# A change to a kernel

A Trainium2 kernel in raw Bass. Each change is traced through the code before it is run; then its result is given, and at the end why.

## The inputs

From the reference program:

~~~python
kernel_name = 'mk_gps_d2_gnn_r8_3b41a7'
~~~

The reference program's inputs, by name, type and shape:

~~~text
x: float32 [1250, 512]
src: int32 [20000]
dst: int32 [20000]
L0_gnn_W_self: float32 [512, 512]
L0_gnn_W_neigh: float32 [512, 512]
L0_gnn_bias: float32 [512]
L0_gnn_gamma: float32 [512]
L0_gnn_beta: float32 [512]
L0_mix_W_v: float32 [512, 512]
L0_mix_W_theta: float32 [512, 512]
L0_ffn_Wq: float32 [512, 1024]
L0_ffn_bq: float32 [1024]
L0_ffn_keys: float32 [8, 2, 256, 64]
L0_ffn_w_down: float32 [65536, 512]
L0_ffn_w_up: float32 [65536, 512]
L1_gnn_W_qkv: float32 [1536, 512]
L1_gnn_b_qkv: float32 [1536]
L1_gnn_W_ff: float32 [512, 512]
L1_gnn_b_ff: float32 [512]
L1_mix_w_qkv: float32 [1536, 512]
L1_mix_w_out: float32 [512, 512]
L1_mix_b_out: float32 [512]
L1_ffn_gw1: float32 [512, 256]
L1_ffn_gb1: float32 [256]
L1_ffn_gw2: float32 [256, 8]
L1_ffn_gb2: float32 [8]
L1_ffn_we1: float32 [8, 512, 1024]
L1_ffn_be1: float32 [8, 1024]
L1_ffn_we2: float32 [8, 1024, 512]
L1_ffn_be2: float32 [8, 512]
~~~

## The kernel

This version passes the check below. Parts that the changes do not touch are left out, as marked.

~~~python
from contextlib import ExitStack
import concourse.bass as bass
from concourse import mybir
F32 = mybir.dt.float32
F32R = mybir.dt.float32r
BF16 = mybir.dt.bfloat16
F16 = mybir.dt.float16
I32 = mybir.dt.int32
U32 = mybir.dt.uint32
U16 = mybir.dt.uint16
ALU = mybir.AluOpType
ACT = mybir.ActivationFunctionType
AX = mybir.AxisListType.X
P = 128
N = 1250
NT = -(-N // P)
NP = NT * P
TAIL = N - (NT - 1) * P
D = 512
KC = D // P
E = 20000
EPAIR = 250
EC = EPAIR // 2
NG = E // EPAIR
HEADS = 8
NKEYS = 256
TOPK = 8
EXP = 8
HID = 1024
HC = HID // P
SPLIT = 4
EPS = 1e-5
NEG = -1e30
CHUNKS = [(0, 512), (512, 512), (1024, 256)]
class Core:
    def __init__(self, nc, ctx, ins, out):
        self.nc, self.ctx, self.ins, self.out = nc, ctx, ins, out
        self.x = ctx.enter_context(nc.sbuf_tensor("x_rows", [P, NT, D], F32))
        self.xnT = ctx.enter_context(nc.sbuf_tensor("xnT", [P, KC, NP], F32))
        self.ident = ctx.enter_context(nc.sbuf_tensor("ident", [P, P], F32))
        self.shares = nc.dram_tensor("edge_shares", (NT, P, NT, P), F32, kind="Internal").ap()
        self.qk_parts = nc.dram_tensor("qk_parts", (2 * HEADS, 2, D // HEADS, NP), F32, kind="Internal").ap()
# ... lines 43 to 50 stand in the diff
        self.live.append(self.nc.alloc_semaphore(name=name))
        return self.live[-1]
    def end_stage(self):
        self.nc.clear_and_free_semaphores(self.live)
        self.live, self.passed = [], None
        self.nc.all_engine_barrier()
class RowStats:
    def __init__(self, c, st, tag):
        sb = lambda n, s: st.enter_context(c.nc.sbuf_tensor(tag + n, s, F32))
        self.c, self.stats, self.mv, self.rstd = c, sb("stats", [P, NT, 6]), sb("mv", [P, NT, 2]), sb("rstd", [P, NT])
        self.root = sb("root", [P, NT])
        self.s_mv, self.s_root = c.sem(tag + "moments"), c.sem(tag + "root")
    def moments(self, dve, part):
# ... lines 64 to 71 left out
        dve.wait_ge(self.s_root, part + 1)
        dve.reciprocal(self.rstd[:, lo:hi], self.root[:, lo:hi])
        dve.drain()
    def roots(self, act):
        for part, (lo, hi) in enumerate(((0, SPLIT), (SPLIT, NT))):
            act.wait_ge(self.s_mv, part + 1)
# ... lines 78 to 81 left out
def wait_alone(c, eng, sem, value):
    eng.wait_ge(sem, value)
    if c.passed is None:
        c.stage += 1
        c.passed = c.sem(f"passed{c.stage}")
    eng.sem_inc(c.passed, 1)
def column(t):
    return bass.ds(t * P, P)
def stage_prepare(c, keep, ahead):
    nc, ins = c.nc, c.ins
    neigh, kv = keep
    ws, keys, bias, gamma = ahead
    with ExitStack() as st:
        sb = lambda n, s, d=F32: st.enter_context(nc.sbuf_tensor(n, s, d))
        ps = lambda n, s: st.enter_context(nc.psum_tensor(n, s, F32))
        wv, wth, wn = sb("wv", [P, KC, D]), sb("wth", [P, KC, D]), sb("wn", [P, KC, D])
        rows, beta = sb("rows", [P, 2, D]), sb("beta", [P, D])
# ... lines 99 to 104 left out
        shifted = sb("shifted", [EC, 2, 2 * NG])
# ... lines 106 to 109 left out
        node_i, node_id = sb("node_i", [P, NP], I32), sb("node_id", [P, NP], F16)
        zero = sb("zero", [P, D], BF16)
        hot_dst, hot_src = sb("hot_dst", [EC, 2, 4, P], BF16), sb("hot_src", [EC, 2, 4, NP], BF16)
        cnt16, share, shareT = sb("cnt16", [P, 2, NP], U16), sb("share", [P, NP]), sb("shareT", [P, NT, P])
        deg, rdeg = sb("deg", [P, 2]), sb("rdeg", [P, 2])
        psB, psT = ps("psB", [P, 6, D]), ps("psT", [P, 2, D])
# ... lines 116 to 119 left out
        s = {n: c.sem("p_" + n) for n in names}
        block = st.enter_context(nc.Block())
# ... lines 122 to 124 left out
        def _(sp):
            sp.dma_start(edge_i[:, 0, :], ins["src"].rearrange("(g e) -> g e", g=NG)).then_inc(s["edges_in"], 16)
            sp.dma_start(edge_i[:, 1, :], ins["dst"].rearrange("(g e) -> g e", g=NG)).then_inc(s["edges_in"], 16)
            for name, lo, hi in (("x0", 0, SPLIT), ("x", SPLIT, NT - 1)):
                sp.dma_start(c.x[:, lo:hi, :], ins["x"][lo * P:hi * P, :].rearrange("(t p) d -> p t d", p=P)).then_inc(s[name], 16)
            sp.wait_ge(s["tail"], 1)
            sp.dma_start(c.x[0:TAIL, NT - 1, :], ins["x"][(NT - 1) * P:N, :]).then_inc(s["x"], 16)
            for w, name in ((wv, "W_vT"), (wth, "W_thetaT"), (wn, "W_neighT")):
                sp.dma_start(w[:, :, :], ins[name].rearrange("(k p) n -> p k n", p=P)).then_inc(s["w"], 16)
            sp.dma_start(beta[:, :], ins["beta"].partition_broadcast(P)).then_inc(s["w"], 16)
            sp.dma_start(ws[:, :, :], ins["W_selfT"].rearrange("(k p) n -> p k n", p=P)).then_inc(s["ahead"], 16)
            for dst, name in ((bias, "bias"), (gamma, "gamma")):
                sp.dma_start(dst[:, :], ins[name].partition_broadcast(P)).then_inc(s["ahead"], 16)
            for i in range(2):
                sp.dma_start(keys[64 * i:64 * i + 64, :, :], ins["keysT"][i]).then_inc(s["ahead"], 16)
            with sp.Fori(0, NT // 2) as j:
                for b in range(2):
                    t = j * 2 + b
                    sp.wait_ge(s["cnt_out"], j * 2 + (b + 1))
                    sp.dma_start(c.counts[bass.ds(t, 1), :, :].rearrange("a p n -> p (a n)"), cnt16[:, b, :]).then_inc(s[f"stored{b}"], 16)
                    wait_alone(c, sp, s["turned_out"], j * 6 + (3 * b + 3))
                    sp.dma_start(c.shares[bass.ds(t, 1), :, :, :].rearrange("u p a n -> p (u a) n"), shareT[:, :, :]).then_inc(s["kept"], 16)
            for b in range(2):
                sp.wait_ge(s[f"stored{b}"], 8 * NT)
            sp.wait_ge(s["kept"], 16 * NT)
            sp.wait_ge(s["ahead"], 80)
        @block.gpsimd
        def _(pool):
            pool.memset(c.x[96:P, NT - 1, :], 0.0).then_inc(s["tail"], 1)
            pool.wait_ge(s["tail"], 1)
            pool.memset(c.ident[:, :], 0.0).then_inc(s["id0"], 1)
            pool.wait_ge(s["id0"], 1)
            pool.affine_select(out=c.ident[:, :], in_=c.ident[:, :], compare_op=ALU.not_equal, fill=1.0,
                               base=0, pattern=[[-1, P]], channel_multiplier=1).then_inc(s["id"], 1)
            pool.memset(ones[:, :], 1.0).then_inc(s["ones"], 1)
            pool.memset(zero[:, :], 0.0).then_inc(s["zero"], 1)
            pool.iota(group_i[:, :], pattern=[[1, NG]], base=0, channel_multiplier=0).then_inc(s["const"], 1)
            pool.iota(tile_i[:, :], pattern=[[P, NT]], base=0, channel_multiplier=0).then_inc(s["const"], 1)
            pool.iota(node_i[:, :], pattern=[[1, NP]], base=0, channel_multiplier=0).then_inc(s["const"], 1)
            pool.wait_ge(s["const"], 3)
            pool.tensor_copy(group_id[:, :], group_i[:, :]).then_inc(s["const"], 1)
            pool.tensor_copy(tile_lo[:, :], tile_i[:, :]).then_inc(s["const"], 1)
            pool.tensor_copy(node_id[:, :], node_i[:, :]).then_inc(s["const"], 1)
        @block.vector
        def _(dve):
# ... lines 170 to 233 left out
            def one_hots(t, b):
                first = dve.value_load(bounds[0:1, bass.ds(t, 1)], min_val=0, max_val=NG - 1)
                many = dve.value_load(bounds[0:1, bass.ds(t + NT, 1)], min_val=1, max_val=NG // 2)
                before = dve.snap(done[b])
# ... lines 238 to 240 left out
                with dve.Fori(0, many) as i:
                    for j in range(4):
                        at = bass.ds(first + i * 2 + j // 2, 1)
# ... lines 244 to 262 left out
        def _(act):
# ... lines 264 to 279 left out
            def turned(t):
# ... lines 281 to 313 left out
        def _(pe):
# ... lines 315 to 372 left out
            def count(t, b):
                many = pe.value_load(bounds[0:1, bass.ds(t + NT, 1)], min_val=1, max_val=NG // 2)
                before = pe.snap(done[b])
# ... lines 376 to 413 left out
RING = 16
STEPS = HEADS // 2
PRODUCTS = 2 * KC + NT
def stage_layer0(c, keep, ahead):
    nc, ins = c.nc, c.ins
    neigh, kv = keep
    ws, keys, bias, gamma = ahead
    with ExitStack() as st:
        sb = lambda n, s, d=F32: st.enter_context(nc.sbuf_tensor("m_" + n, s, d))
        ps = lambda n, s: st.enter_context(nc.psum_tensor("m_" + n, s, F32))
        ring = sb("ring", [P, RING, 2 * D])
        wq, bq = sb("wq", [P, KC, HEADS * P]), sb("bq", [P, HEADS])
        share, h_sum = sb("share", [P, NT, P]), sb("h_sum", [P, D])
# ... lines 427 to 432 left out
        top, top_at = sb("top", [P, 2, 2, TOPK]), sb("top_at", [P, 2, 2, TOPK], U32)
# ... lines 434 to 438 left out
        lowest, expo, total = sb("lowest", [P, HEADS]), sb("expo", [P, HEADS, TOPK]), sb("total", [P, HEADS])
        inner, part, rtotal = sb("inner", [P, 2, TOPK]), sb("part", [P, 2, TOPK]), sb("rtotal", [P, 2])
# ... lines 441 to 445 left out
        block = st.enter_context(nc.Block())
        last_pair = NT * STEPS - 1
        @block.sync
        def _(sp):
            sp.dma_start(share[:, :, :], c.shares[0].rearrange("p a n -> p a n")).then_inc(s["share_in"], 16)
            sp.dma_start(wq[:, :, :], ins["Wq"].rearrange("(k p) n -> p k n", p=P)).then_inc(s["w"], 16)
            sp.dma_start(bq[:, :], ins["bqT"]).then_inc(s["w"], 16)
            for t in range(1, NT):
                sp.wait_ge(s["layer"], t)
                sp.dma_start(share[:, :, :], c.shares[t].rearrange("p a n -> p a n")).then_inc(s["share_in"], 16)
        @block.gpsimd
        def _(pool):
            pool.iota(number_i[:, :], pattern=[[1, TOPK]], base=0, channel_multiplier=0).then_inc(s["number0"], 1)
            pool.wait_ge(s["number0"], 1)
            pool.tensor_copy(number[:, :], number_i[:, :]).then_inc(s["number"], 1)
            for t in range(NT):
                for h in range(HEADS):
                    if h % 2 == 0:
                        pool.wait_ge(s["found"], t * STEPS + h // 2 + 1)
                    for k in range(TOPK):
                        nth = (t * HEADS + h) * TOPK + k
                        slot = nth % RING
                        if nth >= RING:
                            pool.wait_ge(s["slot_free"], nth - RING + 1)
                        pool.indirect_dma_start(ring[:, slot, :], None, ins["table"],
                                                bass.IndirectOffsetOnAxis(rows_at[:, h, k:k + 1], 0)).then_inc(s_land[slot], 16)
# ... lines 472 to 515 left out
        def use(dve, t, h):
            b = h % 2
            for k in range(TOPK):
                nth = (t * HEADS + h) * TOPK + k
                slot = nth % RING
# ... lines 521 to 720 left out
        sb = lambda n, s: st.enter_context(c.nc.sbuf_tensor(n, s, F32))
        keep = sb("neigh", [P, NT, D]), sb("kv", [P, KC, D])
        ahead = sb("ws", [P, KC, D]), sb("keys", [P, HEADS, NKEYS]), sb("bias", [P, D]), sb("gamma", [P, D])
# ... lines 724 to 727 left out
PAIRS = HEADS // 2
def chunked(w):
    return w.rearrange("(k p) n -> p k n", p=P)
def transposed_norm(c, tag, ahead):
    nc = c.nc
    with ExitStack() as st:
        norm = RowStats(c, st, tag)
        rows = st.enter_context(nc.sbuf_tensor(tag + "rows", [P, 2, D], F32))
        psT = st.enter_context(nc.psum_tensor(tag + "psT", [P, 2, D], F32))
        s_rows, s_tr, s_out, s_ahead = (c.sem(tag + n) for n in ("rows_ready", "turned", "stored", "ahead"))
        block = st.enter_context(nc.Block())
        @block.sync
        def _(sp):
            for dst, src in ahead:
                sp.dma_start(dst, src).then_inc(s_ahead, 16)
            sp.wait_ge(s_ahead, 16 * len(ahead))
        @block.vector
        def _(dve):
            norm.moments(dve, 0)
            for b in range(2):
                norm.normalise(dve, b, rows[:, b, :]).then_inc(s_rows, 1)
            norm.moments(dve, 1)
            with dve.Fori(1, NT // 2) as j:
                for b in range(2):
                    dve.wait_ge(s_tr, j * 2 + b)
                    norm.normalise(dve, j * 2 + b, rows[:, b, :]).then_inc(s_rows, 1)
        @block.tensor
        def _(pe):
            pe.sem_inc(s_tr, 1)
            pe.sem_inc(s_out, 1)
            with pe.Fori(0, NT // 2) as j:
                for b in range(2):
                    pe.wait_ge(s_rows, j * 2 + (b + 1))
                    pe.wait_ge(s_out, j * 2 + b)
                    for k in range(KC):
                        mm = pe.transpose(psT[:, b, k * P:(k + 1) * P], rows[:, b, k * P:(k + 1) * P], c.ident[:, :])
                    mm.then_inc(s_tr, 1)
        @block.scalar
        def _(act):
            norm.roots(act)
            with act.Fori(0, NT // 2) as j:
                for b in range(2):
                    wait_alone(c, act, s_tr, j * 2 + (b + 2))
                    act.activation(c.xnT[:, :, column(j * 2 + b)], psT[:, b, :].rearrange("p (k n) -> p k n", k=KC),
                                   ACT.Copy).then_inc(s_out, 1)
def stage_token_mix(c, mix, weights, ahead):
    nc, ins = c.nc, c.ins
    with ExitStack() as st:
        sb = lambda n, s, d=F32: st.enter_context(nc.sbuf_tensor("t_" + n, s, d))
        ps = lambda n, s: st.enter_context(nc.psum_tensor("t_" + n, s, F32))
# ... lines 778 to 788 left out
        block = st.enter_context(nc.Block())
        @block.sync
        def _(sp):
            for dst, src in ahead:
                sp.dma_start(dst, src).then_inc(s["ahead"], 16)
            sp.wait_ge(s["ahead"], 16 * len(ahead))
        @block.gpsimd
        def _(pool):
            pool.memset(kq[:, :, :], 0.0).then_inc(s["kq0"], 1)
            pool.memset(kT[:, :, N:NP], 0.0).then_inc(s["pad"], 1)
# ... lines 799 to 914 left out
def stage_projections(c, v, w, mix):
    nc, ins = c.nc, c.ins
    with ExitStack() as st:
        sb = lambda n, s, d=F32: st.enter_context(nc.sbuf_tensor("p3_" + n, s, d))
        ps = lambda n, s: st.enter_context(nc.psum_tensor("p3_" + n, s, F32))
# ... lines 920 to 926 left out
        block = st.enter_context(nc.Block())
# ... lines 928 to 954 left out
        def _(pool):
            pool.memset(tiny[:, :], 1e-30).then_inc(s["tiny"], 1)
# ... lines 957 to 980 left out
        def _(act):
# ... lines 982 to 988 left out
            for i in range(2 * PAIRS):
# ... lines 990 to 992 left out
                bias, scale = (bq8[:, i:i + 1], 64 ** -0.5) if i < PAIRS else (bqk[:, i:i + 1], 1.0)
                act.activation(full[:, i % 2, :], psP[:, i % 2, :, :].rearrange("p a n -> p (a n)")[:, 0:NP], ACT.Identity,
                               bias=bias, scale=scale).then_inc(s["full"], 1)
# ... lines 996 to 999 left out
        def _(dve):
# ... lines 1001 to 1019 left out
            for t in range(NT):
# ... lines 1021 to 1023 left out
                rows = v_row[:, t % 2, :].rearrange("p (h d) -> p h d", h=HEADS)
# ... lines 1025 to 1032 left out
def stage_edge_attention(c, v, msg, ahead):
    nc = c.nc
    with ExitStack() as st:
        sb = lambda n, s, d=F32: st.enter_context(nc.sbuf_tensor("a_" + n, s, d))
        ps = lambda n, s: st.enter_context(nc.psum_tensor("a_" + n, s, F32))
# ... lines 1038 to 1041 left out
        both, fold = sb("both", [P, 2, P]), sb("fold", [P, 64])
# ... lines 1043 to 1046 left out
        block = st.enter_context(nc.Block())
        def unit(n):
            at, i = n // 4, n % 4
# ... lines 1050 to 1072 left out
        def _(pool):
            pool.memset(prob[:, :, N:NP], 0.0).then_inc(s["pad"], 1)
            for n in range(UNITS):
                m, t, h = unit(n)
                if n >= 4:
                    pool.wait_ge(s["score"], n - 3)
                pool.dma_start(q[:, n % 4, :].bitcast(F32),
                               c.qk_parts[2 * m + h, :, :, :].rearrange("a p n -> (a p) n")[:, t * P:(t + 1) * P]).then_inc(s[f"q{n % 4}"], 16)
# ... lines 1081 to 1220 left out
def stage_join(c, msg, weights, ahead):
    nc = c.nc
    with ExitStack() as st:
        sb = lambda n, s, d=F32: st.enter_context(nc.sbuf_tensor("j_" + n, s, d))
        ps = lambda n, s: st.enter_context(nc.psum_tensor("j_" + n, s, F32))
        wff, bff, bout = weights
        mT, y, rows = sb("mT", [P, 2, KC, P]), sb("y", [P, 2, D]), sb("rows", [P, 2, D])
        stats, mv, var, root, rstd = sb("stats", [P, NT, 6]), sb("mv", [P, NT, 2]), sb("var", [P, NT]), sb("root", [P, NT]), sb("rstd", [P, NT])
        psT, psO, psN = ps("psT", [P, 2, D]), ps("psO", [P, 2, D]), ps("psN", [P, 2, D])
        s = {n: c.sem("j_" + n) for n in ("turned", "mT", "out", "sum_out", "var", "root", "rows", "norm_turned", "norm_out",
                                          "saved0", "saved1", "ahead")}
        block = st.enter_context(nc.Block())
        @block.sync
        def _(sp):
            for dst, src in ahead:
                sp.dma_start(dst, src).then_inc(s["ahead"], 16)
            for t in range(NT):
                sp.wait_ge(s["rows"], t + 1)
                sp.dma_start(c.norm_rows[t * P:(t + 1) * P, :], rows[:, t % 2, :]).then_inc(s[f"saved{t % 2}"], 16)
            for b in range(2):
                sp.wait_ge(s[f"saved{b}"], 16 * (NT // 2))
            sp.wait_ge(s["ahead"], 16 * len(ahead))
        @block.scalar
        def _(act):
            for t in range(NT + 2):
                if t < NT:
                    act.wait_ge(s["turned"], t + 1)
                    if t >= 2:
                        act.wait_ge(s["out"], t - 1)
                    act.activation(mT[:, t % 2, :, :], psT[:, t % 2, :].rearrange("p (k n) -> p k n", k=KC), ACT.Copy).then_inc(s["mT"], 1)
                if 1 <= t <= NT:
                    act.wait_ge(s["var"], t)
                    act.activation(root[:, t - 1:t], var[:, t - 1:t], ACT.Sqrt).then_inc(s["root"], 1)
                if t >= 2:
                    act.wait_ge(s["norm_turned"], t - 1)
                    act.activation(c.xnT[:, :, (t - 2) * P:(t - 1) * P], psN[:, t % 2, :].rearrange("p (k n) -> p k n", k=KC),
                                   ACT.Copy).then_inc(s["norm_out"], 1)
        @block.tensor
        def _(pe):
            def turn(t):
# ... lines 1261 to 1264 left out
                mm.then_inc(s["turned"], 1)
            turn(0)
            for t in range(NT + 2):
# ... lines 1268 to 1276 left out
                if t >= 2:
                    pe.wait_ge(s["rows"], t - 1)
# ... lines 1279 to 1284 left out
        def _(dve):
            dve.tensor_tensor(bff[:, :], bff[:, :], bout[:, :], ALU.add)
            dve.drain()
            for t in range(NT + 1):
# ... lines 1289 to 1299 left out
                if t >= 1:
# ... lines 1301 to 1307 left out
                    dve.tensor_scalar(rows[:, u % 2, :], c.x[:, u, :], mv[:, u, 0:1], rstd[:, u:u + 1],
                                      ALU.subtract, ALU.mult).then_inc(s["rows"], 1)
def stage_attention(c, ahead):
    ins = c.ins
    with ExitStack() as st:
        sb = lambda n, s: st.enter_context(c.nc.sbuf_tensor(n, s, F32))
# ... lines 1314 to 1327 left out
            c.end_stage()
        msg, join = sb("msg", [P, PAIRS * NT, P]), (sb("wff", [P, KC, D]), sb("bff", [P, D]), sb("bout", [P, D]))
        stage_edge_attention(c, heads, msg, [(join[0][:, :, :], chunked(ins["W_ffT"])), (join[1][:, :], ins["b_ff"].partition_broadcast(P)),
                                             (join[2][:, :], ins["b_out"].partition_broadcast(P))])
        c.end_stage()
        stage_join(c, msg, join, ahead)
        c.end_stage()
CHOICES = 2
BLOCKS = (CHOICES * N + EXP * (P - 1)) // P
FEWEST = -(-CHOICES * N // P)
def rows_of(t):
# ... lines 1339 to 1407 stand in the diff
                for i, (a, n) in enumerate(CHUNKS):
                    u = 3 * m + i
                    if u >= 2:
                        pe.wait_ge(s["relu"], u - 1)
                    for k in range(KC):
                        mm = pe.matmul(psG[:, u % 2, 0:n], gw1[:, k, m * P:(m + 1) * P], c.xnT[:, k, a:a + n],
                                       start=k == 0, stop=k == KC - 1)
                    mm.then_inc(s["hidden"], 1)
            pe.wait_ge(s["relu"], 6)
            for t in range(NT):
                for m in range(2):
                    mm = pe.matmul(psL[:, 0, t, :], gT[:, m, t * P:(t + 1) * P], gw2[:, m, :], start=m == 0, stop=m == 1)
            mm.then_inc(s["logits"], 1)
            pe.wait_ge(s["tri"], 1)
# ... lines 1422 to 1436 stand in the diff
                for i, (a, n) in enumerate(CHUNKS):
                    u = 3 * m + i
                    act.wait_ge(s["hidden"], u + 1)
                    act.activation(gT[:, m, a:a + n], psG[:, u % 2, 0:n], ACT.Relu, bias=gb1[:, m:m + 1]).then_inc(s["relu"], 1)
            act.wait_ge(s["shifted"], 1)
# ... lines 1442 to 1450 stand in the diff
            dve.tensor_tensor(logit[:, :, :], psL[:, 0, :, :], gb2[:, :].unsqueeze(1).to_broadcast([P, NT, EXP]), ALU.add)
            dve.drain()
            dve.tensor_reduce(peak[:, :], logit[:, :, :], AX, ALU.max)
            dve.drain()
            dve.tensor_tensor(logit[:, :, :], logit[:, :, :], wide(peak[:, :]), ALU.subtract).then_inc(s["shifted"], 1)
            dve.wait_ge(s["exp"], 1)
            dve.tensor_reduce(total[:, :], expo[:, :, :], AX, ALU.add)
            dve.drain()
            dve.reciprocal(peak[:, :], total[:, :])
            dve.drain()
            dve.tensor_tensor(gate[:, :, :], expo[:, :, :], wide(peak[:, :]), ALU.mult)
            dve.drain()
# ... lines 1463 to 1494 stand in the diff
                dve.drain()
            dve.tensor_scalar(filled_f[:, :], before[:, NT, :], float(P - 1), None, ALU.add)
            dve.drain()
            dve.tensor_copy(filled[:, :], filled_f[:, :])
            dve.drain()
            dve.tensor_scalar(filled[:, :], filled[:, :], 7, None, ALU.arith_shift_right)
            dve.drain()
            dve.tensor_copy(blocks[:, :], filled[:, :])
# ... lines 1503 to 1513 stand in the diff
            dve.tensor_tensor(rank[:, :, :], rank[:, :, :], base[:, :].unsqueeze(1).to_broadcast([P, NT, EXP]), ALU.add)
            dve.drain()
# ... lines 1516 to 1539 stand in the diff
            return eng.value_load(block_count[0:1, bass.ds(e, 1)], min_val=1, max_val=BLOCKS)
        def total_of(eng):
            return eng.value_load(first_block[0:1, EXP:EXP + 1], min_val=FEWEST, max_val=BLOCKS)
        @block.sync
        def _(sp):
            def load(e, b):
# ... lines 1546 to 1569 stand in the diff
            with pool.Fori(0, total - 1) as n:
# ... lines 1571 to 1578 stand in the diff
                pe.wait_ge(s["rows"], n * 16 + 16)
                for k in range(KC):
                    mm = pe.transpose(psT[:, k * P:(k + 1) * P], rows[:, k * P:(k + 1) * P], c.ident[:, :])
                mm.then_inc(s["turned"], 1)
            turn(0)
            with pe.Fori(0, EXP // 2) as i:
                for b in range(2):
                    first, many = first_of(pe, i * 2 + b), count_of(pe, i * 2 + b)
                    wait_alone(c, pe, s[f"w{b}"], i * 32 + 32)
                    with pe.Fori(0, many) as j:
                        n = first + j
                        pe.wait_ge(s["rowsT"], n + 1)
                        pe.wait_ge(s["gelu"], n * HC)
                        for m in range(HC):
                            for k in range(KC):
                                mm = pe.matmul(psU[:, m, :], w1[:, b, k, m * P:(m + 1) * P], rowsT[:, k, :],
                                               start=k == 0, stop=k == KC - 1)
# ... lines 1596 to 1602 stand in the diff
                            mm = pe.matmul(psY[:, :], hT[:, m, :], w2[:, b, m, :], start=m == 0, stop=m == HC - 1)
                        mm.then_inc(s["down"], 1)
        @block.scalar
        def _(act):
            with act.Fori(0, EXP) as e:
                first, many = first_of(act, e), count_of(act, e)
                with act.Fori(0, many) as j:
                    n = first + j
                    wait_alone(c, act, s["down"], n)
                    for m in range(HC):
                        if m % (HC // 2) == 0:
                            wait_alone(c, act, s["hidden" if m else "up"], n + 1)
                        act.activation(hT[:, m, :], psU[:, m, :], ACT.Gelu,
# ... lines 1616 to 1688 stand in the diff
        c = Core(nc, ctx, ins, out)
        layer0(c)
        gate, loads = gate_weights(c, ctx)
        stage_attention(c, loads)
        stage_experts(c, gate)
def host_layout(a):
    import numpy as np
    def cc(v):
        return np.ascontiguousarray(v)
    def T(v):
# ... lines 1699 to 1715 left out
def kernel(**inputs):
# ... lines 1717 to 1720 left out
    ins = {name: nc.dram_tensor("in_" + name, a.shape, mybir.dt.from_np(a.dtype), kind="ExternalInput").ap()
# ... lines 1722 to 1725 left out
~~~

## The check

Each version is built for the chip and then run in the instruction-level simulator with its race detector on. The run must end, and the outputs must be finite and agree with the reference within bounds. A version can fail by a data race, a semaphore race, a deadlock, NaN or inf, wrong values, a read of memory that it has not written, or a refusal by the build. The simulator fills memory that was never written with NaN and refuses most reads of bytes that still belong to an earlier tile. The race detector takes semaphore waits and drains, with what follows from them, as order. Queue order serves between TensorE's matmuls and transposes, except in the row-tile case below; on another engine it does not order a compute instruction's write after an earlier compute instruction's read, whatever the distance. It also counts as data races, when nothing orders them, two engines on one PSUM bank and 32-partition quadrant, reads included; two matmuls from different row tiles of one tiling mode into one bank and quadrant; and two Pool instructions in which different Q7 cores both read or both write the same 16 partitions, the cores being counted from each operand's start partition. A wait on an engine's compute instruction covers its earlier compute instructions. Most reads of SBUF or PSUM bytes last written under another tensor's name are refused, padding included.

## Change 1, to the kernel above

~~~diff
--- before.py
+++ after.py
@@ -43,8 +43,7 @@
         self.log_counts = nc.dram_tensor("edge_log_counts", (NT, P, NP), F32, kind="Internal").ap()
         self.counts = nc.dram_tensor("edge_counts", (NT, P, NP), U16, kind="Internal").ap()
         self.norm_rows = nc.dram_tensor("norm_rows", (NP, D), F32, kind="Internal").ap()
-        self.slot_list = nc.dram_tensor("slot_list", (BLOCKS * P, 1), U32, kind="Internal").ap()
-        self.slot_rows = nc.dram_tensor("slot_rows", (BLOCKS * P, D), F32, kind="Internal").ap()
+        self.sum_rows = nc.dram_tensor("sum_rows", (NP + BLOCKS * P, D), F32, kind="Internal").ap()
         self.live = []
         self.stage, self.passed = 0, None
     def sem(self, name):
@@ -1339,69 +1338,61 @@
     return P if t < NT - 1 else TAIL
 def stage_gate(c, route, weights, ahead):
     nc, ins = c.nc, c.ins
-    share, slot_of, slots, first_block, block_count = route
+    gather_at, scatter_at, slot_share, first_block, block_count = route
     with ExitStack() as st:
         sb = lambda n, s, d=F32: st.enter_context(nc.sbuf_tensor("r_" + n, s, d))
         ps = lambda n, s: st.enter_context(nc.psum_tensor("r_" + n, s, F32))
-        gw1, gw2, gb1, gb2, be2 = weights
+        gw1, gw2, gb1, gb2 = weights
         gT = sb("gT", [P, 2, NP])
         logit, expo, gate = sb("logit", [P, NT, EXP]), sb("expo", [P, NT, EXP]), sb("gate", [P, NT, EXP])
         peak, total, top, top_at = sb("peak", [P, NT]), sb("total", [P, NT]), sb("top", [P, NT, 8]), sb("top_at", [P, NT, 8], U32)
         at, expert_i, expert = sb("at", [P, NT, 8]), sb("expert_i", [P, EXP], I32), sb("expert", [P, EXP])
         gap, second, first, hit = sb("gap", [P, NT]), sb("second", [P, NT]), sb("first", [P, NT]), sb("hit", [P, 2, NT, EXP])
-        part, comb = sb("part", [P, 2, NT, EXP]), sb("comb", [P, NT, EXP])
+        share, part = sb("share", [P, CHOICES, NT]), sb("part", [P, 2, NT, EXP])
         member, below, ones = sb("member", [P, NT, EXP]), sb("below", [P, P]), sb("ones", [P, P])
         rank, tally, before = sb("rank", [P, NT, EXP]), sb("tally", [P, NT, EXP]), sb("before", [P, NT + 1, EXP])
         filled_f, filled, blocks = sb("filled_f", [P, EXP]), sb("filled", [P, EXP], I32), sb("blocks", [P, EXP])
         start, base = sb("start", [P, EXP + 1]), sb("base", [P, EXP])
-        slot_f = sb("slot_f", [P, 2, NT])
-        blank = sb("blank", [P, D])
-        row_id, spare = sb("row_id", [P, NT], U32), sb("spare", [P, BLOCKS], U32)
-        combT = sb("combT", [EXP, NT, P])
-        psG, psL, psC, psB = ps("psG", [P, 2, D]), ps("psL", [P, 3, NT, EXP]), ps("psC", [EXP, 3, D]), ps("psB", [P, 2, D])
-        s = {n: c.sem("r_" + n) for n in ("iota", "expert", "hidden", "relu", "logits", "shifted", "exp", "gap", "exp2", "comb",
-                                          "turned", "combT", "bias", "x", "tri", "both", "member", "ranked", "slot", "list0",
-                                          "listed", "slots", "blank", "blanked", "ahead")}
+        slot_f, slot_of = sb("slot_f", [P, CHOICES * NT]), sb("slot_of", [P, CHOICES * NT], U32)
+        slot_row, slot_block = sb("slot_row", [P, CHOICES * NT], U32), sb("slot_block", [P, CHOICES * NT], U32)
+        place_i, place = sb("place_i", [P, P], I32), sb("place", [P, P])
+        node_i, node = sb("node_i", [P, NT], I32), sb("node", [P, NT])
+        spare_i, spare = sb("spare_i", [P, BLOCKS + 1], I32), sb("spare", [P, BLOCKS + 1])
+        row_hot, block_hot = sb("row_hot", [P, CHOICES * NT, P]), sb("block_hot", [P, CHOICES * NT, BLOCKS + 1])
+        value = sb("value", [P, 2, CHOICES * NT, BLOCKS + 1])
+        found, empty = sb("found", [P, BLOCKS + 1]), sb("empty", [P, BLOCKS + 1])
+        psG, psL, psN = ps("psG", [P, 2, D]), ps("psL", [P, 3, NT, EXP]), ps("psN", [P, 2, BLOCKS + 1])
+        s = {n: c.sem("r_" + n) for n in ("iota", "floats", "hidden", "relu", "logits", "shifted", "exp", "gap", "exp2", "tri", "both",
+                                          "member", "ranked", "rows", "values", "slots", "kept", "ahead")}
         block = st.enter_context(nc.Block())
         def wide(ap):
             return ap.unsqueeze(2).to_broadcast([P, NT, EXP])
         @block.sync
         def _(sp):
-            sp.wait_ge(s["iota"], 7)
-            sp.dma_start(c.slot_list.rearrange("(p b) a -> p (b a)", p=P), spare[:, :]).then_inc(s["list0"], 16)
-            sp.wait_ge(s["blank"], 1)
             for dst, src in ahead:
                 sp.dma_start(dst, src).then_inc(s["ahead"], 16)
-            for i in range(FEWEST, BLOCKS):
-                sp.dma_start(c.slot_rows[i * P:(i + 1) * P, :], blank[:, :]).then_inc(s["blanked"], 16)
-            sp.wait_ge(s["blanked"], 16 * (BLOCKS - FEWEST))
-            sp.wait_ge(s["listed"], 16 * CHOICES * NT)
-            sp.dma_start(slots[:, 0:BLOCKS], c.slot_list.rearrange("(b p) a -> p (b a)", p=P), allow_slow_non_contiguous=True).then_inc(s["slots"], 16)
-            sp.wait_ge(s["slots"], 16)
+            for t in range(NT):
+                sp.dma_start(c.sum_rows[t * P:(t + 1) * P, :], c.x[:, t, :]).then_inc(s["kept"], 16)
+            sp.wait_ge(s["kept"], 16 * NT)
             sp.wait_ge(s["ahead"], 16 * len(ahead))
         @block.gpsimd
         def _(pool):
             pool.iota(expert_i[:, :], pattern=[[1, EXP]], base=0, channel_multiplier=0).then_inc(s["iota"], 1)
-            pool.iota(row_id[:, :], pattern=[[P, NT]], base=0, channel_multiplier=1).then_inc(s["iota"], 1)
-            pool.iota(spare[:, :], pattern=[[0, BLOCKS]], base=NP - 1, channel_multiplier=0).then_inc(s["iota"], 1)
+            pool.iota(place_i[:, :], pattern=[[1, P]], base=0, channel_multiplier=0).then_inc(s["iota"], 1)
+            pool.iota(node_i[:, :], pattern=[[P, NT]], base=1 - NP, channel_multiplier=1).then_inc(s["iota"], 1)
+            pool.iota(spare_i[:, :], pattern=[[P, BLOCKS + 1]], base=1, channel_multiplier=1).then_inc(s["iota"], 1)
             pool.memset(below[:, :], 1.0).then_inc(s["iota"], 1)
             pool.memset(ones[:, :], 1.0).then_inc(s["iota"], 1)
-            pool.memset(blank[:, :], 0.0).then_inc(s["blank"], 1)
-            pool.wait_ge(s["iota"], 5)
-            pool.tensor_copy(expert[:, :], expert_i[:, :]).then_inc(s["iota"], 1)
-            pool.tensor_copy(slots[:, BLOCKS:BLOCKS + 1], spare[:, 0:1]).then_inc(s["iota"], 1)
+            pool.wait_ge(s["iota"], 6)
+            pool.tensor_copy(expert[:, :], expert_i[:, :]).then_inc(s["floats"], 1)
+            pool.tensor_copy(place[:, :], place_i[:, :]).then_inc(s["floats"], 1)
+            pool.tensor_copy(node[:, :], node_i[:, :]).then_inc(s["floats"], 1)
+            pool.tensor_copy(spare[:, :], spare_i[:, :]).then_inc(s["floats"], 1)
             pool.affine_select(out=below[:, :], in_=below[:, :], compare_op=ALU.is_gt, fill=0.0, base=0,
                                pattern=[[1, P]], channel_multiplier=-1).then_inc(s["tri"], 1)
             pool.wait_ge(s["both"], 1)
             pool.affine_select(out=member[:, NT - 1, :], in_=member[:, NT - 1, :], compare_op=ALU.is_ge, fill=0.0,
                                base=TAIL - 1, pattern=[[0, EXP]], channel_multiplier=-1).then_inc(s["member"], 1)
-            pool.wait_ge(s["slot"], 1)
-            pool.wait_ge(s["list0"], 16)
-            for i in range(CHOICES):
-                for t in range(NT):
-                    r = rows_of(t)
-                    pool.indirect_dma_start(c.slot_list, bass.IndirectOffsetOnAxis(slot_of[0:r, i, t:t + 1], 0),
-                                            row_id[0:r, t:t + 1], None).then_inc(s["listed"], 16)
         @block.tensor
         def _(pe):
             for m in range(2):
@@ -1422,15 +1413,13 @@
             pe.wait_ge(s["member"], 1)
             pe.matmul(psL[:, 1, :, :], below[:, :], member[:, :, :], start=True, stop=True)
             pe.matmul(psL[:, 2, :, :], ones[:, :], member[:, :, :], start=True, stop=True).then_inc(s["ranked"], 1)
-            pe.wait_ge(s["comb"], 1)
-            for t in range(NT):
-                mm = pe.transpose(psC[:, t // 4, t % 4 * P:(t % 4 + 1) * P], comb[:, t, :], c.ident[:, :])
-            mm.then_inc(s["turned"], 1)
-            pe.wait_ge(s["combT"], 1)
-            for t in range(NT):
-                if t >= 2:
-                    pe.wait_ge(s["x"], t - 1)
-                pe.matmul(psB[:, t % 2, :], combT[:, t, :], be2[:, :], start=True, stop=True).then_inc(s["bias"], 1)
+            pe.wait_ge(s["values"], 1)
+            for i in range(CHOICES):
+                pe.wait_ge(s["rows"], i + 1)
+                for t in range(NT):
+                    u, r = i * NT + t, rows_of(t)
+                    mm = pe.matmul(psN[:, :, :], row_hot[0:r, u, :], value[0:r, :, u, :], start=u == 0, stop=u == CHOICES * NT - 1)
+            mm.then_inc(s["slots"], 1)
         @block.scalar
         def _(act):
             for m in range(2):
@@ -1442,9 +1431,6 @@
             act.activation(expo[:, :, :], logit[:, :, :], ACT.Exp).then_inc(s["exp"], 1)
             act.wait_ge(s["gap"], 1)
             act.activation(second[:, :], gap[:, :], ACT.Exp).then_inc(s["exp2"], 1)
-            act.wait_ge(s["turned"], 1)
-            act.activation(combT[:, :, :], psC[:, :, :].rearrange("p a (b n) -> p (a b) n", n=P)[:, 0:NT, :],
-                           ACT.Copy).then_inc(s["combT"], 1)
         @block.vector
         def _(dve):
             dve.wait_ge(s["logits"], 1)
@@ -1463,32 +1449,28 @@
             for t in range(NT):
                 dve.max(top[:, t, :], gate[:, t, :])
             dve.drain()
+            dve.tensor_tensor(gap[:, :], top[:, :, 1], top[:, :, 0], ALU.subtract).then_inc(s["gap"], 1)
             for t in range(NT):
                 dve.max_index(top_at[:, t, :], top[:, t, :], gate[:, t, :])
-            dve.tensor_tensor(gap[:, :], top[:, :, 1], top[:, :, 0], ALU.subtract).then_inc(s["gap"], 1)
             dve.drain()
             dve.tensor_copy(at[:, :, :], top_at[:, :, :])
-            dve.wait_ge(s["exp2"], 1)
-            dve.tensor_scalar(first[:, :], second[:, :], 1.0, None, ALU.add)
-            dve.drain()
-            dve.reciprocal(gap[:, :], first[:, :])
-            dve.drain()
-            dve.tensor_tensor(share[:, 1, :], second[:, :], gap[:, :], ALU.mult)
-            dve.tensor_copy(share[:, 0, :], gap[:, :])
-            dve.wait_ge(s["iota"], 7)
+            dve.wait_ge(s["floats"], 4)
+            dve.drain()
             ids = expert[:, :].unsqueeze(1).to_broadcast([P, NT, EXP])
             for i in range(CHOICES):
                 dve.tensor_tensor(hit[:, i, :, :], wide(at[:, :, i]), ids, ALU.is_equal)
             dve.drain()
             dve.tensor_tensor(member[:, :, :], hit[:, 0, :, :], hit[:, 1, :, :], ALU.add).then_inc(s["both"], 1)
-            for i in range(CHOICES):
-                dve.tensor_tensor(part[:, i, :, :], hit[:, i, :, :], wide(share[:, i, :]), ALU.mult)
-            dve.drain()
-            dve.tensor_tensor(comb[:, :, :], part[:, 0, :, :], part[:, 1, :, :], ALU.add).then_inc(s["comb"], 1)
+            dve.wait_ge(s["exp2"], 1)
+            dve.tensor_scalar(first[:, :], second[:, :], 1.0, None, ALU.add)
+            dve.drain()
+            dve.reciprocal(share[:, 0, :], first[:, :])
+            dve.drain()
+            dve.tensor_tensor(share[:, 1, :], second[:, :], share[:, 0, :], ALU.mult)
+            dve.memset(before[:, 0, :], 0.0)
+            dve.memset(start[:, 0:1], 0.0)
             dve.wait_ge(s["ranked"], 1)
             dve.tensor_copy(tally[:, :, :], psL[:, 2, :, :])
-            dve.memset(before[:, 0, :], 0.0)
-            dve.memset(start[:, 0:1], 0.0)
             dve.drain()
             for t in range(NT):
                 dve.tensor_tensor(before[:, t + 1, :], before[:, t, :], tally[:, t, :], ALU.add)
@@ -1503,11 +1485,9 @@
             dve.drain()
             dve.tensor_scalar(blocks[:, :], blocks[:, :], 1.0, None, ALU.max)
             dve.drain()
-            dve.tensor_copy(block_count[:, :], blocks[:, :])
             for e in range(EXP):
                 dve.tensor_tensor(start[:, e + 1:e + 2], start[:, e:e + 1], blocks[:, e:e + 1], ALU.add)
                 dve.drain()
-            dve.tensor_copy(first_block[:, :], start[:, :])
             dve.tensor_scalar(base[:, :], start[:, 0:EXP], float(P), None, ALU.mult)
             dve.tensor_tensor(rank[:, :, :], psL[:, 1, :, :], before[:, 0:NT, :], ALU.add)
             dve.drain()
@@ -1516,24 +1496,50 @@
             for i in range(CHOICES):
                 dve.tensor_tensor(part[:, i, :, :], hit[:, i, :, :], rank[:, :, :], ALU.mult)
             dve.drain()
-            dve.tensor_reduce(slot_f[:, :, :], part[:, :, :, :], AX, ALU.add)
-            dve.drain()
-            dve.tensor_copy(slot_of[:, :, :], slot_f[:, :, :]).then_inc(s["slot"], 1)
-            for t in range(NT):
-                dve.wait_ge(s["bias"], t + 1)
-                dve.tensor_tensor(c.x[:, t, :], c.x[:, t, :], psB[:, t % 2, :], ALU.add).then_inc(s["x"], 1)
+            dve.tensor_reduce(slot_f[:, :], part[:, :, :, :].rearrange("p i t e -> p (i t) e"), AX, ALU.add)
+            dve.drain()
+            dve.tensor_copy(slot_of[:, :], slot_f[:, :])
+            dve.drain()
+            dve.tensor_scalar(slot_row[:, :], slot_of[:, :], P - 1, None, ALU.bitwise_and)
+            dve.tensor_scalar(slot_block[:, :], slot_of[:, :], 7, None, ALU.logical_shift_right)
+            dve.drain()
+            wide_b = [P, CHOICES * NT, BLOCKS + 1]
+            dve.tensor_tensor(block_hot[:, :, :], slot_block[:, :].unsqueeze(2).to_broadcast(wide_b),
+                              place[:, 0:BLOCKS + 1].unsqueeze(1).to_broadcast(wide_b), ALU.is_equal)
+            dve.drain()
+            for i in range(CHOICES):
+                own = slice(i * NT, (i + 1) * NT)
+                dve.tensor_tensor(value[:, 0, own, :], block_hot[:, own, :], node[:, :].unsqueeze(2).to_broadcast([P, NT, BLOCKS + 1]), ALU.mult)
+            dve.tensor_tensor(value[:, 1, :, :], block_hot[:, :, :],
+                              share[:, :, :].rearrange("p i t -> p (i t)").unsqueeze(2).to_broadcast(wide_b), ALU.mult).then_inc(s["values"], 1)
+            for i in range(CHOICES):
+                own = slice(i * NT, (i + 1) * NT)
+                dve.tensor_tensor(row_hot[:, own, :], slot_row[:, own].unsqueeze(2).to_broadcast([P, NT, P]),
+                                  place[:, :].unsqueeze(1).to_broadcast([P, NT, P]), ALU.is_equal).then_inc(s["rows"], 1)
+            dve.tensor_copy(block_count[:, :], blocks[:, :])
+            dve.tensor_copy(first_block[:, :], start[:, :])
+            dve.wait_ge(s["slots"], 1)
+            dve.tensor_scalar(found[:, :], psN[:, 0, :], float(NP - 1), None, ALU.add)
+            dve.tensor_copy(slot_share[:, 0:BLOCKS + 1], psN[:, 1, :])
+            dve.drain()
+            dve.tensor_copy(gather_at[:, :], found[:, :])
+            dve.scalar_tensor_tensor(out=empty[:, :], in0=found[:, :], scalar=float(NP - 1), in1=spare[:, :], op0=ALU.is_equal, op1=ALU.mult)
+            dve.drain()
+            dve.tensor_tensor(scatter_at[:, :], found[:, :], empty[:, :], ALU.add)
 def stage_expert_layers(c, route, weights):
     nc, ins = c.nc, c.ins
-    share, slot_of, slots, first_block, block_count = route
+    gather_at, scatter_at, slot_share, first_block, block_count = route
     with ExitStack() as st:
         sb = lambda n, s, d=F32: st.enter_context(nc.sbuf_tensor("e_" + n, s, d))
         ps = lambda n, s: st.enter_context(nc.psum_tensor("e_" + n, s, F32))
-        w1, w2, be1 = weights
-        at, rows, rowsT = sb("at", [P, 1], U32), sb("rows", [P, D]), sb("rowsT", [P, KC, P])
-        hT, y = sb("hT", [P, HC, P]), sb("y", [P, D])
+        w1, w2, be1, be2 = weights
+        at, out_at, rows, rowsT = sb("at", [P, 1], U32), sb("out_at", [P, 1], U32), sb("rows", [P, D]), sb("rowsT", [P, KC, P])
+        hT, sum_y, y = sb("hT", [P, HC, P]), sb("sum", [P, D]), sb("y", [P, D])
         psT, psU, psY = ps("psT", [P, D]), ps("psU", [P, HC, P]), ps("psY", [P, D])
-        s = {n: c.sem("e_" + n) for n in ("w0", "w1", "at", "rows", "turned", "rowsT", "up", "hidden", "gelu", "down", "y", "stored")}
+        s = {n: c.sem("e_" + n) for n in ("w0", "w1", "be2", "at", "rows", "turned", "rowsT", "up", "hidden", "gelu", "down", "taken",
+                                          "y", "out_at", "stored", "all", "out")}
         block = st.enter_context(nc.Block())
+        PARTS = 10
         def first_of(eng, e):
             return eng.value_load(first_block[0:1, bass.ds(e, 1)], min_val=0, max_val=BLOCKS)
         def count_of(eng, e):
@@ -1546,24 +1552,34 @@
                 sp.dma_start(w1[:, b, :, :], ins["we1"][bass.ds(e, 1), :, :].rearrange("e (k p) n -> p (e k) n", p=P)).then_inc(s[f"w{b}"], 16)
                 sp.dma_start(w2[:, b, :, :], ins["we2"][bass.ds(e, 1), :, :].rearrange("e (k p) n -> p (e k) n", p=P)).then_inc(s[f"w{b}"], 16)
             sp.sem_inc(s["w0"], 32)
+            for e in range(EXP):
+                sp.dma_start(be2[:, e, :], ins["be2"][e].partition_broadcast(P)).then_inc(s["be2"], 16)
             load(1, 1)
             with sp.Fori(1, EXP // 2) as i:
                 for b in range(2):
                     done = first_of(sp, i * 2 + (b - 1))
                     wait_alone(c, sp, s["down"], done)
                     load(i * 2 + b, b)
+            sp.wait_ge(s["all"], 1)
+            for i in range(PARTS):
+                rows_i = slice(i * (N // PARTS), (i + 1) * (N // PARTS))
+                sp.dma_start(c.out[rows_i, :], c.sum_rows[rows_i, :]).then_inc(s["out"], 16)
+            sp.wait_ge(s["out"], 16 * PARTS)
         @block.gpsimd
         def _(pool):
             total = total_of(pool)
             def fetch(n):
                 wait_alone(c, pool, s["turned"], n)
-                pool.tensor_copy(at[:, :], slots[:, bass.ds(n, 1)]).then_inc(s["at"], 1)
+                pool.tensor_copy(at[:, :], gather_at[:, bass.ds(n, 1)]).then_inc(s["at"], 1)
                 wait_alone(c, pool, s["at"], n + 1)
                 pool.indirect_dma_start(rows[:, :], None, c.norm_rows, bass.IndirectOffsetOnAxis(at[:, 0:1], 0)).then_inc(s["rows"], 16)
             def store(n):
                 wait_alone(c, pool, s["y"], n + 1)
-                pool.dma_start(c.slot_rows[bass.ds(n * P, P), :], y[:, :]).then_inc(s["stored"], 16)
-            pool.tensor_copy(at[:, :], slots[:, 0:1]).then_inc(s["at"], 1)
+                pool.tensor_copy(out_at[:, :], scatter_at[:, bass.ds(n, 1)]).then_inc(s["out_at"], 1)
+                wait_alone(c, pool, s["out_at"], n + 1)
+                pool.indirect_dma_start(c.sum_rows, bass.IndirectOffsetOnAxis(out_at[:, 0:1], 0), y[:, :], None,
+                                        compute_op=ALU.add).then_inc(s["stored"], 16)
+            pool.tensor_copy(at[:, :], gather_at[:, 0:1]).then_inc(s["at"], 1)
             pool.wait_ge(s["at"], 1)
             pool.indirect_dma_start(rows[:, :], None, c.norm_rows, bass.IndirectOffsetOnAxis(at[:, 0:1], 0)).then_inc(s["rows"], 16)
             fetch(1)
@@ -1571,8 +1587,9 @@
                 fetch(n + 2)
                 store(n)
             store(total - 1)
+            wait_alone(c, pool, s["rows"], total * 16 + 16)
             wait_alone(c, pool, s["stored"], total * 16)
-            wait_alone(c, pool, s["rows"], total * 16 + 16)
+            pool.sem_inc(s["all"], 1)
         @block.tensor
         def _(pe):
             def turn(n):
@@ -1596,7 +1613,7 @@
                             if m % (HC // 2) == HC // 2 - 1:
                                 mm.then_inc(s["up" if m < HC // 2 else "hidden"], 1)
                         turn(n + 1)
-                        pe.wait_ge(s["y"], n)
+                        pe.wait_ge(s["taken"], n)
                         for m in range(HC):
                             if m % (HC // 4) == 0:
                                 pe.wait_ge(s["gelu"], n * HC + (m + HC // 4))
@@ -1616,73 +1633,44 @@
                                        bias=be1[:, bass.ds(e * HC + m, 1)]).then_inc(s["gelu"], 1)
         @block.vector
         def _(dve):
-            total = total_of(dve)
             def keep_turned(n):
                 dve.wait_ge(s["turned"], n + 1)
                 dve.tensor_copy(rowsT[:, :, :], psT[:, :].rearrange("p (k n) -> p k n", k=KC)).then_inc(s["rowsT"], 1)
-            def keep_output(n):
+            def keep_output(n, e):
                 dve.wait_ge(s["down"], n + 1)
+                dve.tensor_tensor(sum_y[:, :], psY[:, :], be2[:, bass.ds(e, 1), :].rearrange("p e d -> p (e d)"), ALU.add).then_inc(s["taken"], 1)
+                dve.drain()
                 dve.wait_ge(s["stored"], n * 16)
-                dve.tensor_copy(y[:, :], psY[:, :]).then_inc(s["y"], 1)
+                dve.tensor_scalar(y[:, :], sum_y[:, :], slot_share[:, bass.ds(n, 1)], None, ALU.mult).then_inc(s["y"], 1)
+                dve.drain()
             keep_turned(0)
-            with dve.Fori(0, total) as n:
-                dve.wait_ge(s["hidden"], n + 1)
-                keep_turned(n + 1)
-                keep_output(n)
-def stage_combine(c, route):
-    nc = c.nc
-    share, slot_of, slots, first_block, block_count = route
-    depth = 8
-    with ExitStack() as st:
-        got = st.enter_context(nc.sbuf_tensor("c_got", [P, depth, D], F32))
-        s_got = [c.sem(f"c_got{i}") for i in range(depth)]
-        s_used, s_out = c.sem("c_used"), c.sem("c_out")
-        block = st.enter_context(nc.Block())
-        @block.gpsimd
-        def _(pool):
-            for t in range(NT):
-                for i in range(CHOICES):
-                    n, r = t * CHOICES + i, rows_of(t)
-                    if n >= depth:
-                        pool.wait_ge(s_used, n - depth + 1)
-                    pool.indirect_dma_start(got[0:r, n % depth, :], None, c.slot_rows,
-                                            bass.IndirectOffsetOnAxis(slot_of[0:r, i, t:t + 1], 0)).then_inc(s_got[n % depth], 16)
-        @block.vector
-        def _(dve):
-            for t in range(NT):
-                for i in range(CHOICES):
-                    n, r = t * CHOICES + i, rows_of(t)
-                    dve.wait_ge(s_got[n % depth], 16 * (n // depth + 1))
-                    dve.drain()
-                    dve.scalar_tensor_tensor(out=c.x[0:r, t, :], in0=got[0:r, n % depth, :], scalar=share[0:r, i, t:t + 1],
-                                             in1=c.x[0:r, t, :], op0=ALU.mult, op1=ALU.add).then_inc(s_used, 1)
-        @block.sync
-        def _(sp):
-            for t in range(NT):
-                r = rows_of(t)
-                sp.wait_ge(s_used, CHOICES * (t + 1))
-                sp.dma_start(c.out[t * P:t * P + r, :], c.x[0:r, t, :]).then_inc(s_out, 16)
-            sp.wait_ge(s_out, 16 * NT)
+            dve.wait_ge(s["be2"], 16 * EXP)
+            with dve.Fori(0, EXP) as e:
+                first, many = first_of(dve, e), count_of(dve, e)
+                with dve.Fori(0, many) as j:
+                    n = first + j
+                    dve.wait_ge(s["hidden"], n + 1)
+                    keep_turned(n + 1)
+                    keep_output(n, e)
 def gate_weights(c, st):
     ins = c.ins
     sb = lambda n, s: st.enter_context(c.nc.sbuf_tensor("x_" + n, s, F32))
-    gate = sb("gw1", [P, KC, 2 * P]), sb("gw2", [P, 2, EXP]), sb("gb1", [P, 2]), sb("gb2", [P, EXP]), sb("be2", [EXP, D])
-    gw1, gw2, gb1, gb2, be2 = gate
+    gate = sb("gw1", [P, KC, 2 * P]), sb("gw2", [P, 2, EXP]), sb("gb1", [P, 2]), sb("gb2", [P, EXP])
+    gw1, gw2, gb1, gb2 = gate
     return gate, [(gw1[:, :, :], chunked(ins["gw1"])), (gw2[:, :, :], chunked(ins["gw2"])), (gb1[:, :], ins["gb1T"]),
-                  (gb2[:, :], ins["gb2"].partition_broadcast(P)), (be2[:, :], ins["be2"])]
+                  (gb2[:, :], ins["gb2"].partition_broadcast(P))]
 def stage_experts(c, gate):
     ins = c.ins
     with ExitStack() as st:
         sb = lambda n, s, d: st.enter_context(c.nc.sbuf_tensor("x_" + n, s, d))
-        route = (sb("share", [P, CHOICES, NT], F32), sb("slot_of", [P, CHOICES, NT], U32), sb("slots", [P, BLOCKS + 1], U32),
+        route = (sb("gather_at", [P, BLOCKS + 1], U32), sb("scatter_at", [P, BLOCKS + 1], U32), sb("slot_share", [P, 2 * BLOCKS], F32),
                  sb("first_block", [P, EXP + 1], I32), sb("block_count", [P, EXP], I32))
-        layers = sb("w1", [P, 2, KC, HID], F32), sb("w2", [P, 2, HC, D], F32), sb("be1", [P, EXP * HC], F32)
+        layers = (sb("w1", [P, 2, KC, HID], F32), sb("w2", [P, 2, HC, D], F32), sb("be1", [P, EXP * HC], F32),
+                  sb("be2", [P, EXP, D], F32))
         stage_gate(c, route, gate, [(layers[0][:, 0, :, :], chunked(ins["we1"][0])), (layers[1][:, 0, :, :], chunked(ins["we2"][0])),
                                     (layers[2][:, :], ins["be1T"])])
         c.end_stage()
         stage_expert_layers(c, route, layers)
-        c.end_stage()
-        stage_combine(c, route)
         c.end_stage()
 def build(nc, ins, out):
     with ExitStack() as ctx:
~~~

### Trace

1. The hunks in order.
- Core: `slot_list` and `slot_rows` give way to DRAM `sum_rows` (NP + BLOCKS*P, D).
- `stage_gate` head: new tiles `place`, `node`, `spare`, `row_hot`, `block_hot`, `value`, `found`, `empty`; `psC` and `psB` give way to `psN` [P, 2, BLOCKS+1]; new semaphores `floats`, `rows`, `values`, `kept`. SP copies `c.x` to `sum_rows`. Pool runs four iotas and four copies.
- Gate PE: 20 matmuls accumulate into `psN`.
- Gate ACT: the `combT` copy is removed.
- Gate DVE: `gap` moves up, `share` moves down, the memsets move up. New slot arithmetic fills `gather_at`, `scatter_at`, `slot_share`.
- Expert stage: `be2` [P, EXP, D], `out_at`, `sum_y`; semaphores `be2`, `taken`, `out_at`, `all`, `out`. The store becomes an accumulating scatter, and SP copies `sum_rows` to `c.out`.
- `stage_combine` is removed.

2. Constants. NT=10, NP=1280, TAIL=98, BLOCKS=(2500+1016)//128=27, BLOCKS+1=28, N//PARTS=125. `sum_rows` has 4736 rows.

3. SBUF per partition in `stage_gate`, in bytes.
- Core: `x` 20480, `xnT` 20480, `ident` 512, together 41472.
- Gate weights: 4096+64+8+32=4200.
- Route: 112+112+216+36+32=508.
- Layers: `w1` 32768, `w2` 32768, `be1` 256, `be2` 16384, together 82176.
- Locals: `gT` 10240, `row_hot` 10240, `value` 4480, `block_hot` 2240, `place_i`/`place` 1024, `below`/`ones` 1024, about 6000 of small tiles.

The total is near 164000 against about 208 KiB. PSUM: `psG` 2 banks, `psL` 960 B, `psN` 224 B. Space fits.

4. Gate Pool. Four iotas and two memsets give `iota`=6, which `pool.wait_ge(s["iota"], 6)` meets exactly. That wait orders the four copies and the `below` select. The copies give `floats`=4, awaited by DVE before `expert`, `place`, `node`, `spare` are read. SP no longer waits on `iota`, and its removed waits served only removed buffers.

5. Gate DVE, first half. Is `gap` safe in its new place? It reads `top` after the drain and raises `gap`; ACT reads it, and DVE no longer writes it again. `at` is copied, then drained after the `floats` wait, then read for `hit`. `share[:, 0, :]` is drained before `share[:, 1, :]` reads it. The memsets of `before` and `start` are covered by the drain after the `tally` copy. `first_block` and `block_count` are copied from `start` and `blocks` long after their drains.

6. Slot arithmetic. `slot_of` is drained, `slot_row` and `slot_block` are drained, `block_hot` is drained, then `value` is written. `values` rides on the last `value` write and covers the earlier two. `rows` counts 1, 2 for the halves of `row_hot`, matching `pe.wait_ge(s["rows"], i + 1)`. The integer ops are U32 to U32, and the compares have two SBUF inputs starting at partition 0. Tail partitions 98..127 hold finite slot values and are cut off by `0:r` at u=9 and u=19.

7. `psN`. The output is 128 partitions by 56 fp32 columns, one bank, with `start` only at u=0. DVE's last reads of `psL` precede the `values` increment, so PE writes `psN` after them. DVE reads `psN` after `slots`. For token id k, `node` = k-1279, so `found` = k for a filled slot (at most 1249) and 1279 for an empty one. `scatter_at` for empty slot (p, b) is 1279+1+128b+p = 1280+128b+p, unique within a column. A token appears once per expert, so filled indices are unique too. Column 27 would reach 4863, but `store(n)` runs only to n = total-1 ≤ 26, whose largest index is 1280+3328+127=4735, in range.

8. Expert stage, PSUM and `sum_y`. PE waits `taken` ≥ n before writing `psY` for block n, and `taken` is raised by the add that reads `psY` for n-1. The add follows `down` ≥ n+1. `sum_y` is drained before the multiply, and the trailing drain orders that read before the next write. `be2` gets 8 DMAs, awaited at 128. The DVE nested loops visit n = 0..total-1 in order, since every count is at least 1. `slot_share` columns 0..27 are written in the gate; n ≤ 26.

9. `y` and the accumulations. The write of `y` for block n waits `stored` ≥ 16n. The scatter for n waits `y` ≥ n+1, so only one scatter is in flight: block 1's needs `y`=2, which needs `stored`=16. The Trainium skill, "DMA: Bandwidth & Descriptors", warns that accumulating DMAs lose writes unless the earlier one's semaphore is awaited; this chain supplies that. `out_at` is rewritten after the `y` ≥ n+1 wait, thus after scatter n-1 completed. No deadlock arises: `fetch(n+2)` needs `turned` ≥ n+2, raised by `turn(n+1)`, which PE issues before `down` for n, and `rows` for block n+1 came from an earlier fetch.

10. Final copy. `all` is raised after `stored` ≥ 16·total; SP then copies ten runs of 125 rows, 0..1249. The value is x + Σ share·(expert output + be2), which is what `comb` times `be2` and `stage_combine` added before.

11. Who writes `sum_rows` before the first accumulating read? The same skill page states that an accumulate reads its destination and writes it later. The only plain write is `sp.dma_start(c.sum_rows[t * P:(t + 1) * P, :], c.x[:, t, :])` for t = 0..9, rows 0..1279. Rows 1280..4735 get no write; the `blank` tile and its zero fills were removed with nothing in their place. Do empty slots occur? 2500 choices are spread over total·128 slots, and 2500 = 19·128+68, so at least one block is partly empty on any input. With eight experts nearly every last block is. At the first such block, `indirect_dma_start(c.sum_rows, ..., compute_op=ALU.add)` reads rows 1280+128n+p, which no instruction has written. They hold NaN fill, and the sum written back is NaN.

12. Weighing. Steps 3 to 10 show space, semaphore counts and orders that close, and rows 0..1249 never mix with the spare rows, so `c.out` would be finite and right. The one fault is step 11, met on every schedule at the last block of the first expert with padding: the scatter reads never-written DRAM. It should be reported as a read of unwritten memory, or as NaN on the way. If the accumulate's own read is not checked, the NaN stays in spare rows and the run passes. A build refusal of the accumulating scatter is a smaller risk. The forecast is the unwritten read.

Verdict before the run: it reads memory that it has not written, or goes out of bounds (chance of passing: 38 in 100).

### Result

The version passed the check.

## Why change 1 passed

A near version failed with a data race:

~~~text
RaceCondition: Single-core race (core 0)
WRITE(e_out_at) without proper synchronization with prior op READ(e_out_at) that updates e_stored to 16, but this WRITE only waited on e_stored >= 0 since its last clear or decrement (420 increments before that are not counted).
Prior Instruction I-18215 :  PL DMACopy out=[dt.float32@sum_rows_set:[[512, 4736], [1, 512]]] in=[dt.float32@e_y_set:[[512, 128], [1, 512]], dt.uint32@e_out_at_set:[[1, 128], [1, 1]], R[Pool_last_index_18213]] queue=qPoolDynamic mode=Copy oob_is_err=True cce_op=AluOpType.add single_packet=False ant_dge_precooked=False  update:S[e_stored]+=16
[cut]
~~~

From that version to this one:

~~~diff
--- before.py
+++ after.py
@@ -1575,7 +1575,7 @@
                 pool.indirect_dma_start(rows[:, :], None, c.norm_rows, bass.IndirectOffsetOnAxis(at[:, 0:1], 0)).then_inc(s["rows"], 16)
             def store(n):
+                wait_alone(c, pool, s["y"], n + 1)
                 pool.tensor_copy(out_at[:, :], scatter_at[:, bass.ds(n, 1)]).then_inc(s["out_at"], 1)
                 wait_alone(c, pool, s["out_at"], n + 1)
-                wait_alone(c, pool, s["y"], n + 1)
                 pool.indirect_dma_start(c.sum_rows, bass.IndirectOffsetOnAxis(out_at[:, 0:1], 0), y[:, :], None,
                                         compute_op=ALU.add).then_inc(s["stored"], 16)
@@ -1643,4 +1643,5 @@
                 dve.wait_ge(s["stored"], n * 16)
                 dve.tensor_scalar(y[:, :], sum_y[:, :], slot_share[:, bass.ds(n, 1)], None, ALU.mult).then_inc(s["y"], 1)
+                dve.drain()
             keep_turned(0)
             dve.wait_ge(s["be2"], 16 * EXP)
~~~

The tightest place is the single index tile `out_at`. `store(n)` rewrites it, and the scatter of block n-1 reads it until that DMA completes. In this version `wait_alone(c, pool, s["y"], n + 1)` stands before `pool.tensor_copy(out_at[:, :], scatter_at[:, bass.ds(n, 1)])`. DVE raises `y` to n+1 only after `dve.wait_ge(s["stored"], n * 16)`, so the previous scatter has landed before the copy. The same chain keeps one accumulating scatter in flight.

In the near version the `y` wait came after the copy. The message matches: the WRITE of `e_out_at` waited only on `e_stored >= 0`, while I-18215, which reads it, raises `e_stored` to 16. That is the scatter of `store(0)` against the copy in `store(1)`: every later copy follows a wait of `y` ≥ 2, which implies `stored` ≥ 16. The near version also lacked the `dve.drain()` after the write of `y`, which orders the read of `sum_y` before its next write; the message does not report that line. The message names the pair and how far the write had waited, and the Trainium skill, "DMA: Bandwidth & Descriptors", says that of the semaphore's values only the full completion increment tells that a DMA is done.

Rows 1280 to 4735 of `sum_rows` get no plain write, and empty slots accumulate onto them. The run accepted this. Each empty slot has a row of its own among them, nothing reads those rows afterwards, and `c.out` takes only rows 0 to 1249. Behaviour on a chip: not run.

The trace in hindsight. Step 11 has its facts right: only rows 0..1279 are written, and 2500 = 19·128+68 forces empty slots. The error is in step 12: "It should be reported as a read of unwritten memory, or as NaN on the way." That assumed, unchecked, that an accumulating DMA's read of its own destination in an Internal DRAM tensor is refused, or that NaN left in scratch rows fails the run. The run shows neither. The check states that never-written memory is filled with NaN and that the outputs must be finite. The printed code shows where that NaN can go: `c.sum_rows[rows_i, :]` covers 10 runs of 125 rows, and no gather reads `sum_rows`. Steps 7, 10 and 12 had already established this, and step 12 named the pass as the alternative, yet ranked it lower. Step 9 closed the real risk, the `out_at` rewrite, with the right line. The recount finds no false number.

To carry over. When an accumulating scatter sends padding slots to unwritten spare rows of a float32 DRAM tensor, follow whether any later instruction reads those rows before forecasting a failure; here none did, and the run passed. When an indirect DMA's index tile is reused, check that its rewrite follows a wait that implies the previous DMA's full completion count.
